# A change to a kernel

A Trainium2 kernel in raw Bass. Each change is traced through the code before it is run; then its result is given, and at the end why.

## The inputs

The reference program's inputs, by name, type and shape:

~~~text
x: float32 [4, 512, 256]
ctx_1024: float32 [4, 512, 256]
mask_Bx1xS2_ik0: int32 [4, 1, 512]
mask_BxSxS2_ik0: int32 [4, 512, 512]
L0_attn_Wq: float32 [256, 256]
L0_attn_bq: float32 [256]
L0_attn_Wk: float32 [256, 256]
L0_attn_bk: float32 [256]
L0_attn_Wv: float32 [256, 256]
L0_attn_bv: float32 [256]
L0_xattn_Wq: float32 [256, 256]
L0_xattn_bq: float32 [256]
L0_xattn_Wk: float32 [256, 256]
L0_xattn_bk: float32 [256]
L0_xattn_Wv: float32 [256, 256]
L0_xattn_bv: float32 [256]
L0_ffn_Wr: float32 [256, 8]
L0_ffn_br: float32 [8]
L0_ffn_W1: float32 [8, 256, 512]
L0_ffn_b1: float32 [8, 512]
L0_ffn_W2: float32 [8, 512, 256]
L0_ffn_b2: float32 [8, 256]
L1_attn_Wq: float32 [256, 256]
L1_attn_Wk: float32 [256, 256]
L1_attn_Wv: float32 [256, 256]
L1_attn_Wo: float32 [256, 256]
L1_xattn_Wq: float32 [256, 256]
L1_xattn_bq: float32 [256]
L1_xattn_Wk: float32 [256, 256]
L1_xattn_bk: float32 [256]
L1_xattn_Wv: float32 [256, 256]
L1_xattn_bv: float32 [256]
L1_xattn_Wo: float32 [256, 256]
L1_xattn_bo: float32 [256]
L1_ffn_Wqkv: float32 [6, 256, 3072]
L1_ffn_q_scale: float32 [6, 64]
L1_ffn_k_scale: float32 [6, 64]
L1_ffn_Wo: float32 [6, 1024, 256]
L1_ffn_ln_g: float32 [6, 256]
L1_ffn_ln_b: float32 [6, 256]
L1_ffn_W1: float32 [6, 256, 1364]
L1_ffn_b1: float32 [6, 1364]
L1_ffn_W2: float32 [6, 682, 256]
L1_ffn_b2: float32 [6, 256]
~~~

## The kernel

This version passes the check below. Parts that the changes do not touch are left out, as marked.

~~~python
from contextlib import ExitStack, contextmanager
import concourse.bass as bass
from concourse import mybir
P = 128
F32 = mybir.dt.float32
ALU = mybir.AluOpType
ACT = mybir.ActivationFunctionType
AX = mybir.AxisListType
PSUM_BANKS = 8
BANK = 512
LOWEST = -3.0e38
LN_EPS = 1e-5
MASKED = -1.0e30
class Psum:
    def __init__(self, shared, first=0):
        self.first = first
# ... lines 17 to 20 left out
        assert key not in self.bank, key
# ... lines 22 to 25 left out
    def ap(self, key):
        return self.tensor[:, self.bank[key], :]
    def sem_filled(self, key):
        return self.filled[self.bank[key]]
    def sem_drained(self, key):
        return self.drained[self.bank[key]]
# ... lines 32 to 39 left out
    def count(self, key, it):
        return self.start(key, it) + self.number[key]
class MlpStageWeights:
    def __init__(self, nc, ctx, shared, w, tabs):
        L, D, QKV = w["Wqkv"].shape
        INNER, HID, TB, DH = QKV // 3, w["W2"].shape[1], 4, 64
        KC, OC, HC = D // P, INNER // P, -(-HID // P)
        HREM = HID - (HC - 1) * P
        def sb(name, shape):
            return ctx.enter_context(nc.sbuf_tensor("f_" + name, shape, F32, side="right"))
        def sem(name):
            return shared["sems"].enter_context(nc.semaphore("f_" + name))
        self.source, self.tabs, self.HC, self.HREM, self.HID = w, tabs, HC, HREM, HID
# ... lines 53 to 56 left out
        self.b1a = sb("b1a", [P, HC])
        self.b1g = sb("b1g", [P, HC])
# ... lines 59 to 72 stand in the diff
        _, KC, _ = self.wqkv.shape
        D = self.wo.shape[2]
        self.w1 = ctx.enter_context(nc.sbuf_tensor("f_w1", [P, KC, 2 * self.HID], F32))
        self.w2 = ctx.enter_context(nc.sbuf_tensor("f_w2", [P, self.HC, D], F32))
# ... lines 77 to 94 left out
def stage_l1_ffn(nc, shared, weights, before):
    ident, x_all = shared["ident"], shared["x"]
    w = weights.source
    L, D, QKV = w["Wqkv"].shape
    INNER = QKV // 3
    HID = w["W2"].shape[1]
    H, DH = 16, 64
    WINDOW = 64
    TB = 4
    NB = x_all.shape[1] // TB
# ... lines 105 to 108 left out
    HALF = INNER // 2
    G = H // 4
    QK_SCALE = 8.0
    with ExitStack() as ctx:
        def sb(name, shape):
            return ctx.enter_context(nc.sbuf_tensor("f_" + name, shape, F32))
        def sem(name):
            return shared["sems"].enter_context(nc.semaphore("f_" + name))
        tab = sb("tab", [P, TB, 4, DH])
# ... lines 118 to 120 left out
        qks, rope, band = weights.qks, weights.rope, weights.band
        w_attn, w_wo, w_ffn, consts = weights.w_attn, weights.w_wo, weights.w_ffn, weights.consts
# ... lines 123 to 127 left out
        ss = sb("ss", [P, 2, 4 * 8])
        rn = sb("rn", [P, 2, 4 * 8])
# ... lines 130 to 143 stand in the diff
        xnT = sb("xnT", [P, KC, TB * P])
        stat = sb("stat", [P, TB, 12])
        mv = sb("mv", [P, TB, 2])
        rstd = sb("rstd", [P, 2, TB])
# ... lines 148 to 153 stand in the diff
        xin_ready = sem("xin_ready")
        sq_ready = sem("sq_ready")
# ... lines 156 to 189 left out
        def iteration():
            yield from [("xs",), *project(0, range(6)), ("ln",), ("pow", 0), *project(1, (0, 1)), ("xn",)]
            yield from [("norm", 0), *project(1, range(2, 6)), ("pow", 1), ("tr", 0), ("xnt",)]
            for n in range(N + 3):
# ... lines 194 to 208 left out
                if 3 <= n:
                    yield ("pv", *divmod(n - 3, G))
            yield ("f2", 3)
            yield ("wo", TB - 1)
        ITS = L * NB
        phases = []
        every = list(iteration())
        for steps, first, end in (([("tab",), ("xt",)], -1, 0),
                                  ([step for step in every if step[0] not in MLP], 0, 1), (every, 1, ITS),
                                  ([step for step in every if step[0] in MLP], ITS, ITS + 1)):
            ps = Psum(shared, first)
            ring = {"p": 0, "t": 0}
# ... lines 221 to 227 stand in the diff
                    for i in range(2):
# ... lines 229 to 231 left out
                elif kind in ("qkv", "wo", "f2", "f1"):
# ... lines 233 to 236 left out
            phases.append((steps, ps, first, end))
        @contextmanager
        def each(engine, first, end):
            if end - first == 1:
                yield first
            else:
                with engine.Fori(first, end) as it:
# ... lines 244 to 251 stand in the diff
            return ap.rearrange("p (h d) -> p h d", d=DH)
        block = ctx.enter_context(nc.Block())
        @block.sync
        def _(sp):
            def announce(l, which=("attn", "wo", "ffn")):
                if "attn" in which:
                    sp.wait_ge(w_attn, (l + 1) * 80)
                    sp.sem_inc(attn_weights, NB)
                if "wo" in which:
                    sp.wait_ge(w_wo, (l + 1) * 16)
                    sp.sem_inc(wo_weights, NB)
# ... lines 263 to 271 stand in the diff
                key = [step for step in every if step[0] == "qkv"][-1]
                sp.wait_ge(ps.sem_filled(key), ps.count(key, last))
                weights.load_attn(sp, l)
                key = ("wo", TB - 1)
# ... lines 276 to 285 stand in the diff
            def transposes(key, it, parts):
                pe.wait_ge(ps.sem_drained(key), ps.before(key, it))
                for n, (slot, src) in enumerate(parts):
                    mm = nc.tensor.transpose(ps.ap(key)[:, slot * P:(slot + 1) * P], src, ident[:])
                mm.then_inc(ps.sem_filled(key), 1)
            def wait_drained(key, it):
                pe.wait_ge(ps.sem_drained(key), ps.count(key, it))
            pe.wait_ge(pads, 1)
            for steps, ps, first, end in phases:
                with each(pe, first, end) as it:
                    for step in steps:
# ... lines 297 to 323 left out
                        elif kind == "s":
                            t, g = step[1:]
                            if g % 2 == 0:
                                wait_drained(("tr", t, g // 2), it)
                                wait_drained(("tr", t, 2 + g // 2), it)
# ... lines 329 to 366 stand in the diff
                            t = step[1]
# ... lines 368 to 380 left out
                        elif kind == "f1":
# ... lines 382 to 387 left out
                            for i in (1, 0):
                                key = step + (i,)
                                pe.wait_ge(ps.sem_drained(key), ps.before(key, it))
                                for c in range(KC):
                                    at = i * HID + ch * P
                                    mm = nc.tensor.matmul(ps.ap(key)[0:m, :], w1[:, c, at:at + m], xnT[:, c, :],
                                                          start=c == 0, stop=c == KC - 1)
                                mm.then_inc(ps.sem_filled(key), 1)
                        elif kind == "f2":
                            t = step[1]
                            pe.wait_ge(ps.sem_drained(step), ps.before(step, it))
                            for c in range(HC):
                                if t == 0:
                                    pe.wait_ge(h_ready, mlp_of(it) * HC + c + 1)
                                m = P if c < HC - 1 else HREM
# ... lines 403 to 417 stand in the diff
                act.wait_ge(ps.sem_filled(key), ps.count(key, it))
            act.wait_ge(pads, 1)
            for steps, ps, first, end in phases:
                with each(act, first, end) as it:
                    for step in steps:
                        kind = step[0]
                        if kind == "xt":
                            for c in range(KC):
                                key = ("xt", c)
                                wait_filled(key, it)
                                nc.scalar.copy(xsT[:, c, c:c + TB * P], ps.ap(key)).then_inc(ps.sem_drained(key), 1)
                        elif kind == "qkv":
                            t, i = step[1:]
                            if i < 4 and t >= 2:
                                old = ("tr", t - 2, i)
                                wait_filled(old, it)
# ... lines 434 to 439 left out
                            dst = raw[:, (4 * t + i) % 8, :] if i < 4 else v[:, t, (i - 4) * HALF:(i - 3) * HALF]
                            nc.scalar.copy(dst, ps.ap(step)).then_inc(ps.sem_drained(step), 1)
                        elif kind == "tr":
                            t = step[1]
                            for i in range(4):
                                key = step + (i,)
# ... lines 446 to 465 stand in the diff
                                key = ("o", t, g // 2)
# ... lines 467 to 469 left out
                                nc.scalar.copy(oT[:, 4 * (g // 2):4 * (g // 2) + 4, :],
# ... lines 471 to 490 left out
        @block.vector
        def _(dve):
            def wait_filled(key, it):
                dve.wait_ge(ps.sem_filled(key), ps.count(key, it))
            def wait_drained(key, it):
# ... lines 496 to 507 stand in the diff
                    for step in steps:
                        kind = step[0]
                        if kind == "qkv":
# ... lines 511 to 530 left out
                            nc.vector.tensor_reduce(ss[:, t % 2, 8 * i:8 * i + 8], heads(sq[:, n % 2, :]), AX.X,
                                                    ALU.add).then_inc(ss_ready, 1)
# ... lines 533 to 537 left out
                        elif kind == "norm":
                            t = step[1]
                            dve.wait_ge(rn_ready, it * TB + t + 1)
                            nc.vector.tensor_scalar(rq8[:, t, :], rn[:, t % 2, 0:H], QK_SCALE, None, ALU.mult)
                            for i in range(2, 4):
# ... lines 543 to 545 left out
                                norm = rn[:, t % 2, 8 * i:8 * i + 8].unsqueeze(2).broadcast_to([P, 8, DH])
                                nc.vector.tensor_tensor(k, k, norm, ALU.mult).then_inc(qk_ready, 1)
                        elif kind == "s":
                            t, g = step[1:]
# ... lines 550 to 557 stand in the diff
                                dve.sem_inc(passed, 1)
# ... lines 559 to 567 stand in the diff
                                wait_drained(step + (i,), it)
# ... lines 569 to 576 stand in the diff
                            nc.vector.reciprocal(rs[:, t % 2, 4 * g:4 * g + 4],
                                                 sums[:, t % 2, 4 * g:4 * g + 4]).then_inc(rs_ready, 1)
# ... lines 579 to 585 stand in the diff
                            t = step[1]
                            if t == 0 and first > 0:
                                dve.wait_ge(x1b_ready, mlp_of(it) + 1)
                            wait_filled(step, it)
                            nc.vector.tensor_tensor(x1[:, t, :], ps.ap(step)[:, 0:D],
                                                    x_all[:, it % NB * TB + t, :],
                                                    ALU.add).then_inc(ps.sem_drained(step), 1)
                            if t == TB - 1:
                                wait_drained(step, it)
                                dve.sem_inc(x1_ready, 1)
                        elif kind == "ln":
# ... lines 597 to 603 left out
                            dve.sem_inc(passed, 1)
# ... lines 605 to 608 left out
                            nc.vector.tensor_scalar(rstd[:, 0, :], mv[:, :, 1], LN_EPS, None,
                                                    ALU.add).then_inc(eps_ready, 1)
# ... lines 611 to 618 left out
                        elif kind == "f1":
# ... lines 620 to 626 left out
                            nc.vector.scalar_tensor_tensor(
                                out=hT[0:m, ch, :], in0=ps.ap(step + (0,))[0:m], scalar=b1a[0:m, ch:ch + 1],
                                in1=hT[0:m, ch, :], op0=ALU.add, op1=ALU.mult).then_inc(h_ready, 1)
                            dve.wait_ge(h_ready, f * HC + ch + 1)
                            dve.sem_inc(ps.sem_drained(step + (0,)), 1)
                        elif kind == "f2":
# ... lines 633 to 636 left out
                            nc.vector.tensor_tensor(x_all[:, mlp_of(it) % NB * TB + t, :], ps.ap(step)[:, 0:D],
                                                    xn[:, t, :], ALU.add).then_inc(ps.sem_drained(step), 1)
                            if t == TB - 1:
                                wait_drained(step, it)
                                dve.sem_inc(x_ready, 1)
# ... lines 642 to 648 stand in the diff
            pool.sem_inc(x_ready, NB - 1)
            for steps, ps, first, end in phases:
                with each(pool, first, end) as it:
                    for step in steps:
# ... lines 653 to 656 left out
                        elif kind == "tab":
                            pool.wait_ge(attn_weights, it + 2)
                            for i in range(4):
                                ins = nc.gpsimd.tensor_tensor(tab[:, :, i, :], rope[:, :, i, :],
                                                              qks[:, i:i + 1, :].broadcast_to([P, TB, DH]), ALU.mult)
                            ins.then_inc(tab_ready, 1)
                        elif kind == "qkv":
# ... lines 664 to 669 left out
                            nc.gpsimd.tensor_tensor(q, rot[:, n % 2, 0, :], rot[:, n % 2, 1, :],
                                                    ALU.add).then_inc(rope_done, 1)
# ... lines 672 to 681 left out
                        elif kind == "xnt":
                            for c in range(KC):
                                key = step + (c,)
                                pool.wait_ge(ps.sem_filled(key), ps.count(key, it))
                            pool.wait_ge(ffn_weights, mlp_of(it) + 1)
                            nc.gpsimd.tensor_tensor(xn[:], x1[:], b2[:].unsqueeze(1).broadcast_to([P, TB, D]),
                                                    ALU.add).then_inc(x1b_ready, 1)
class Norm:
    def __init__(self, nc, shared, ctx, stage, y):
        self.nc, self.y, self.x_all, self.half_pow = nc, y, shared["x"], shared["half_pow"]
        self.tiles = y.shape[1]
        def sb(name, shape):
            return ctx.enter_context(nc.sbuf_tensor(f"{stage}_{name}", shape, F32))
        def sem(name):
            return shared["sems"].enter_context(nc.semaphore(f"{stage}_{name}"))
# ... lines 697 to 705 left out
    def vector(self, dve, it):
# ... lines 707 to 711 left out
        dve.sem_inc(self.passed, 1)
# ... lines 713 to 716 left out
        nc.vector.tensor_scalar(self.rstd[:, 0, :], self.mv[:, :, 1], LN_EPS, None, ALU.add).then_inc(self.eps_ready, 1)
# ... lines 718 to 726 left out
def stage_wide_attention(nc, shared, stage, w, rope, cross):
    ident, x_all = shared["ident"], shared["x"]
    D = x_all.shape[2]
    TB = 4
    NB = x_all.shape[1] // TB
    S = TB * P
    KC = D // P
    scale = float(D) ** -0.5 if cross else 128.0 ** -0.5
    with ExitStack() as ctx:
        def sb(name, shape, dt=F32):
            return ctx.enter_context(nc.sbuf_tensor(f"{stage}_{name}", shape, dt))
        def sem(name):
            return shared["sems"].enter_context(nc.semaphore(f"{stage}_{name}"))
        ps = Psum(shared)
# ... lines 741 to 743 left out
        qT = sb("qT", [P, KC, S])
        kT = sb("kT", [P, KC, S])
        v = sb("v", [P, TB, D])
        prob = sb("prob", [P, 2, S])
        pT = sb("pT", [P, 2, S])
# ... lines 749 to 782 left out
        steps += [("pt", TB - 1), ("pv", TB - 1), ("ln",)]
        banks = {"xt": (0, 1), "q": (2, 3), "k": (0, 1), "v": (2, 3)}
        for step in steps:
# ... lines 786 to 791 left out
            elif kind == "pt":
                ps.fill(step, 0 + step[1] % 2)
            elif kind == "pv":
                ps.fill(step, 6 + step[1] % 2)
        ps.finish(shared, NB)
        block = ctx.enter_context(nc.Block())
        @block.sync
        def _(sp):
            if not cross:
                return
            with sp.Fori(0, NB) as it:
# ... lines 803 to 806 left out
        @block.tensor
        def _(pe):
            def empty(key, it):
                pe.wait_ge(ps.sem_drained(key), ps.before(key, it))
            def drained(key, it):
                pe.wait_ge(ps.sem_drained(key), ps.count(key, it))
# ... lines 813 to 837 left out
                                mm = nc.tensor.matmul(ps.ap(key), w["W" + kind][:, c, e * P:(e + 1) * P],
                                                      (xT if kind == "q" else srcT)[:, c, :],
                                                      start=c == 0, stop=c == KC - 1)
# ... lines 841 to 922 left out
        def _(dve):
# ... lines 924 to 941 left out
            with dve.Fori(0, NB) as it:
                for step in steps:
                    kind = step[0]
                    if kind in ("q", "k"):
                        dst = qT if kind == "q" else kT
# ... lines 947 to 1002 left out
        def _(pool):
            pool.wait_ge(w["landed"], w["loads"])
            with pool.Fori(0, NB) as it:
# ... lines 1006 to 1008 left out
                for c in range(KC):
                    key = ("xt", c)
                    pool.wait_ge(ps.sem_filled(key), ps.count(key, it))
                nc.gpsimd.tensor_tensor(xb[:], xin[:], w["bv"][:].unsqueeze(1).broadcast_to([P, TB, D]),
                                        ALU.add).then_inc(xb_ready, 1)
                norm.gpsimd(pool, it)
def stage_moe(nc, shared, w):
    ident, x_all = shared["ident"], shared["x"]
    D = x_all.shape[2]
    TB = 4
    NB = x_all.shape[1] // TB
    S = TB * P
    KC = D // P
    E = w["Wr"].shape[2]
    HID = w["W1"].shape[3]
    HC = HID // P
    TOP_K = 2
    with ExitStack() as ctx:
        def sb(name, shape):
            return ctx.enter_context(nc.sbuf_tensor(f"m_{name}", shape, F32))
        def sem(name):
            return shared["sems"].enter_context(nc.semaphore(f"m_{name}"))
        ps = Psum(shared)
# ... lines 1032 to 1060 left out
        for step in steps:
# ... lines 1062 to 1071 left out
                ring["h"] += 1
            elif kind in ("o", "b2"):
                ps.fill(step, (6, 7, 2, 3)[ring["o"] % 4])
                ring["o"] += 1
        ps.finish(shared, NB)
        block = ctx.enter_context(nc.Block())
        @block.tensor
        def _(pe):
            def empty(key, it):
                pe.wait_ge(ps.sem_drained(key), ps.before(key, it))
            def drained(key, it):
                pe.wait_ge(ps.sem_drained(key), ps.count(key, it))
            pe.wait_ge(w["landed"], w["loads"])
            with pe.Fori(0, NB) as it:
# ... lines 1086 to 1136 left out
        def _(act):
            def filled(key, it):
                act.wait_ge(ps.sem_filled(key), ps.count(key, it))
            act.wait_ge(w["landed"], w["loads"])
            with act.Fori(0, NB) as it:
                for step in steps:
                    kind = step[0]
                    if kind == "xin":
                        key = ("b2", TB - 1)
                        act.wait_ge(ps.sem_drained(key), ps.last_time(key, it))
                        nc.scalar.copy(xin[:], x_all[:, bass.ds(it * TB, TB), :]).then_inc(xin_ready, 1)
                    elif kind == "xt":
                        for c in range(KC):
                            filled(step + (c,), it)
                            nc.scalar.copy(xT[:, c, :], ps.ap(step + (c,))).then_inc(ps.sem_drained(step + (c,)), 1)
# ... lines 1152 to 1232 left out
def stage_head_attention(nc, shared, stage, w, cross, preload=None):
    ident, x_all = shared["ident"], shared["x"]
    D = x_all.shape[2]
    TB = 4
    NB = x_all.shape[1] // TB
    S = TB * P
    KC = D // P
    H, DH, ROWS = 16, 16, 32
    HPC = P // ROWS
    QC = H // HPC
    scale = float(DH) ** -0.5
    with ExitStack() as ctx:
        def sb(name, shape, dt=F32):
            return ctx.enter_context(nc.sbuf_tensor(f"{stage}_{name}", shape, dt))
        def sem(name):
            return shared["sems"].enter_context(nc.semaphore(f"{stage}_{name}"))
        xin = sb("xin", [P, TB, D])
        xT = sb("xT", [P, KC, S])
        qT = sb("qT", [P, H, S])
        kT = sb("kT", [P, QC, S])
        v = sb("v", [P, TB, H, ROWS])
        prob = sb("prob", [P, 4, S])
        pT = sb("pT", [P, 2 * HPC, S])
# ... lines 1256 to 1312 left out
        phases = []
        for steps, first, end in ((project_next(), -1, 0), (list(batch(False, True)), 0, 1),
# ... lines 1315 to 1338 left out
            phases.append((steps, ps, first, end))
        @contextmanager
        def each(engine, first, end):
            if end - first == 1:
                yield first
            else:
                with engine.Fori(first, end) as it:
                    yield it
        def keys(t):
            return S if cross else (t + 1) * P
        block = ctx.enter_context(nc.Block())
        @block.sync
        def _(sp):
            if preload:
                preload(sp)
# ... lines 1354 to 1359 left out
            with sp.Fori(1, NB) as b:
                sp.wait_ge(mask_ready, b)
                load(b)
        @block.tensor
        def _(pe):
            def empty(key, it):
                pe.wait_ge(ps.sem_drained(key), ps.before(key, it))
            def drained(key, it):
                pe.wait_ge(ps.sem_drained(key), ps.count(key, it))
            pe.wait_ge(w["landed"], w["loads"])
            for steps, ps, first, end in phases:
                with each(pe, first, end) as it:
                    for step in steps:
# ... lines 1373 to 1390 left out
                                mm = nc.tensor.matmul(ps.ap(step), w["W" + kind][:, c, e * P:(e + 1) * P],
                                                      (xT if kind == "q" else srcT)[:, c, :],
                                                      start=c == 0, stop=c == KC - 1)
# ... lines 1394 to 1424 left out
                        elif kind == "pv":
# ... lines 1426 to 1428 left out
                            okey = ("o", t)
                            if g == 0:
                                empty(okey, it)
                            for k in range(keys(t) // P):
                                for j in range(HPC):
                                    rows = slice(j * ROWS, (j + 1) * ROWS)
# ... lines 1435 to 1461 left out
        def copy_queries(waits, eng, ps, step, it):
# ... lines 1463 to 1466 left out
            for j in range(HPC):
                rows = slice(j * ROWS, (j + 1) * ROWS)
                out, src = qT[rows, HPC * e + j, :], ps.ap(step)[rows]
# ... lines 1470 to 1482 left out
        def _(act):
# ... lines 1484 to 1486 left out
            for steps, ps, first, end in phases:
                with each(act, first, end) as it:
                    for step in steps:
# ... lines 1490 to 1505 left out
                        elif kind == "s":
# ... lines 1507 to 1509 left out
                            pr = prob[:, n % 4, 0:keys(t)]
# ... lines 1511 to 1524 left out
        def _(dve):
# ... lines 1526 to 1530 left out
            for steps, ps, first, end in phases:
                with each(dve, first, end) as it:
                    for step in steps:
# ... lines 1534 to 1536 left out
                        elif kind == "v":
                            for i in range(2):
# ... lines 1539 to 1541 left out
                                src = ps.ap(key).rearrange("p (t h d) -> p t h d", t=2, d=DH)
# ... lines 1543 to 1618 left out
def mk_decoder(nc, ins, out):
    B, S, D = ins["x"].shape
    TILES = B * S // P
    scratch = nc.dram_tensor("x_before_mlp", [P, TILES, D], F32, kind="Internal").ap()
    with ExitStack() as ctx:
        def sb(c, name, shape, dt=F32):
            return c.enter_context(nc.sbuf_tensor(name, shape, dt))
# ... lines 1626 to 1630 left out
        landed = {n: ctx.enter_context(nc.semaphore("landed_" + n)) for n in ("x", "a0", "x0", "moe", "a1", "x1")}
        shared["sems"] = ctx
        for n in ("filled", "drained"):
            shared[n] = [ctx.enter_context(nc.semaphore(f"bank{b}_{n}")) for b in range(PSUM_BANKS)]
        shared["contents"] = [8] * PSUM_BANKS
        made = ctx.enter_context(nc.semaphore("made"))
        with ExitStack() as attention:
# ... lines 1638 to 1677 left out
            E, _, HID = ins["L0_ffn_W1"].shape
# ... lines 1679 to 1684 left out
            moe["W1"] = weight("moe", "W1", [P, E, KC, HID], ins["L0_ffn_W1"].rearrange("e (c p) n -> p e c n", p=P))
            moe["W2"] = weight("moe", "W2", [P, E, HID // P, D],
                               ins["L0_ffn_W2"].rearrange("e (c p) n -> p e c n", p=P))
            for st, d in (("a0", a0), ("x0", x0), ("moe", moe), ("a1", a1), ("x1", x1)):
                d["landed"], d["loads"] = landed[st], 16 * sum(1 for s, _, _ in loads if s == st)
            with nc.Block() as block:
                @block.sync
                def _(sp):
                    sp.dma_start(ident[:], ins["ident"]).then_inc(landed["x"], 16)
                    sp.dma_start(x_all[:], ins["x"].rearrange("b (t p) d -> p (b t) d", p=P)
                                 ).then_inc(landed["x"], 16)
                    for st, dst, src in sorted(loads, key=lambda load: ORDER.index(load[0])):
                        sp.dma_start(dst, src).then_inc(landed[st], 16)
                    sp.wait_ge(landed["x"], 32)
                @block.vector
                def _(dve):
                    for bank in range(PSUM_BANKS):
                        dve.sem_inc(shared["filled"][bank], 8)
                        dve.sem_inc(shared["drained"][bank], 8)
# ... lines 1704 to 1716 left out
def stage_final(nc, shared, scratch, out):
    x_all = shared["x"]
    _, TILES, D = x_all.shape
    TB = 4
    NB = TILES // TB
    with ExitStack() as ctx:
        x_old = ctx.enter_context(nc.sbuf_tensor("x_old", [P, TILES, D], F32))
        y = ctx.enter_context(nc.sbuf_tensor("z_y", [P, TILES, D], F32))
        norm = Norm(nc, shared, ctx, "z", y)
        old_landed = ctx.enter_context(nc.semaphore("z_old_landed"))
        summed = ctx.enter_context(nc.semaphore("z_summed"))
        stored = ctx.enter_context(nc.semaphore("z_stored"))
        out_v = out.rearrange("b (t p) d -> p (b t) d", p=P)
        with nc.Block() as block:
            @block.sync
            def _(sp):
                sp.dma_start(x_old[:], scratch).then_inc(old_landed, 16)
                sp.wait_ge(norm.x_ready, 1)
                sp.dma_start(out_v, x_all[:]).then_inc(stored, 16)
                sp.wait_ge(stored, 16)
            @block.vector
            def _(dve):
                dve.wait_ge(old_landed, 16)
                nc.vector.tensor_tensor(y[:], x_old[:], x_all[:], ALU.add).then_inc(summed, 1)
                dve.wait_ge(summed, 1)
                norm.vector(dve, 0)
            @block.gpsimd
            def _(pool):
                norm.gpsimd(pool, 0)
def tables():
    import numpy as np
    f32 = np.float32
    S, D, E, DH = 512, 256, 8, 64
# ... lines 1750 to 1758 left out
    t["causal"] = tiled(np.where(k > q, -1e10, 0.0))
    t["before"] = np.where(np.arange(E)[None] < np.arange(E)[:, None], 1.0, 0.0)
    half = np.arange(0, DH, 2, dtype=f32)
    freq = (f32(1.0) / f32(10000.0) ** (half / f32(DH))).astype(f32)
    ang = np.concatenate([pos[:, None] * freq[None]] * 2, -1).astype(f32)
    base = ((half + f32(0.4 * DH)) / f32(1.4 * DH)).astype(f32)
    power = ((pos - S // 2) / 32).astype(f32)
    sc = (base[None] ** power[:, None]).astype(f32)
    sc = np.concatenate([sc, sc], -1)
    sign = np.where(np.arange(DH) < DH // 2, -1, 1).astype(f32)
    cos, sin = np.cos(ang), np.sin(ang) * sign
    inv_sc = (f32(1.0) / sc).astype(f32)
    t["rope"] = np.stack([cos * sc, sin * sc, cos * inv_sc, sin * inv_sc], 1).reshape(S // P, P, 4, DH).transpose(
        1, 0, 2, 3)
    p, j = np.arange(P)[:, None], np.arange(2 * P)[None]
    near = (P + p - j >= 0) & (P + p - j <= 64)
    t["band"] = np.stack([np.where(near & (j >= P), 0.0, -1e30), np.where(near, 0.0, -1e30)], 1)
    return {n: np.ascontiguousarray(a, dtype=f32) for n, a in t.items()}
def lay_out(inputs):
    import numpy as np
    a = {n: np.asarray(v) for n, v in inputs.items()}
# ... lines 1780 to 1782 left out
    def columns(v, chunks):
        out = np.zeros(v.shape[:-1] + (chunks * P,), v.dtype)
        out[..., :v.shape[-1]] = v
        return out.reshape(v.shape[:-1] + (chunks, P)).swapaxes(-1, -2)
    def spaced(v):
        out = np.zeros(v.shape[:-1] + (D // 16, 32), v.dtype)
# ... lines 1789 to 1834 left out
~~~

## The check

Each version is built for the chip and then run in the instruction-level simulator with its race detector on. The run must end, and the outputs must be finite and agree with the reference within bounds. A version can fail by a data race, a semaphore race, a deadlock, NaN or inf, wrong values, a read of memory that it has not written, or a refusal by the build. The simulator fills memory that was never written with NaN and refuses most reads of bytes that still belong to an earlier tile.

## Change 1, to the kernel above

~~~diff
--- before.py
+++ after.py
@@ -59,14 +59,17 @@
         self.b2 = sb("b2", [P, D])
         self.qks = sb("qks", [P, 4, DH])
         self.rope = sb("rope", [P, TB, 4, DH])
-        self.band = sb("band", [P, 2, 2 * P])
+        self.band = sb("band", [P, 2, P])
         self.w_attn = sem("w_attn")
         self.w_wo = sem("w_wo")
         self.w_ffn = sem("w_ffn")
         self.consts = sem("consts")
     def load_first(self, sp):
         sp.dma_start(self.rope[:], self.tabs["rope"]).then_inc(self.consts, 16)
-        sp.dma_start(self.band[:], self.tabs["band"]).then_inc(self.consts, 16)
+        band, W = self.tabs["band"], P // 2
+        sp.dma_start(self.band[0:W, :, 0:W], band[0:W, :, P:P + W]).then_inc(self.consts, 16)
+        sp.dma_start(self.band[0:W, :, W:P], band[0:W, :, W:P]).then_inc(self.consts, 16)
+        sp.dma_start(self.band[W:P], band[W:P, :, P:2 * P]).then_inc(self.consts, 16)
         self.load_attn(sp, 0)
         self.load_wo(sp, 0)
     def place_mlp(self, nc, ctx):
@@ -130,14 +133,15 @@
         half_pow = sb("half_pow", [P, 4 * 8])
         rq8 = sb("rq8", [P, TB, H])
         qT = sb("qT", [P, H // 2, P])
-        kT = sb("kT", [P, H // 2, (TB + 1) * P])
+        kT = sb("kT", [P, H // 2, TB * P])
         v = sb("v", [P, TB, INNER])
-        prob = sb("prob", [P, 12, 2 * P])
+        v_near = sb("v_near", [P, TB, INNER])
+        prob = sb("prob", [P, 12, P])
         mx = sb("mx", [P, 2, H])
         nb = sb("nb", [P, 2, H])
         sums = sb("sums", [P, 2, H])
         rs = sb("rs", [P, 2, H])
-        pT = sb("pT", [P, 4, BANK])
+        pT = sb("pT", [P, 2, BANK])
         oT = sb("oT", [P, OC, P])
         xs = sb("xs", [P, TB, P])
         xn = sb("xn", [P, TB, D])
@@ -148,6 +152,8 @@
         x1 = sb("x1", [P, TB, D])
         hT = sb("hT", [P, HC, TB * P])
         pads = sem("pads")
+        near_ready = [sem(f"near_ready{t}") for t in range(TB)]
+        scores_clear = sem("scores_clear")
         saved = sem("saved")
         passed = sem("passed")
         tab_ready = sem("tab_ready")
@@ -221,7 +227,7 @@
             for step in steps:
                 kind = step[0]
                 if kind in ("xt", "tr", "xnt", "pt"):
-                    for i in range(4 if kind == "tr" else 2):
+                    for i in range({"tr": 4, "pt": 1}.get(kind, 2)):
                         ps.fill(step + (i,), 2 + ring["t"] % 2)
                         ring["t"] += 1
                 elif kind == "s":
@@ -244,8 +250,14 @@
                     yield it
         def mlp_of(it):
             return it - 1
-        def unseen(t):
-            return P - WINDOW if t else P
+        W = WINDOW
+        def key_blocks(ap, t, half):
+            blocks = ap.rearrange("p (k j) -> p k j", j=W)
+            if half:
+                return blocks[:, 2 * t:2 * t + 2, :]
+            if t:
+                return blocks[:, 2 * t - 1:2 * t + 1, :][:, ::-1, :]
+            return blocks[:, 0:2 * TB:2 * TB - 1, :]
         NQ = 4 * TB
         NG = G * TB
         def heads(ap):
@@ -263,9 +275,18 @@
                 if "ffn" in which:
                     sp.wait_ge(w_ffn, (l + 1) * 128)
                     sp.sem_inc(ffn_weights, NB)
+            def copy_near(ps, it):
+                for t in range(TB):
+                    key = ("qkv", t, 5)
+                    sp.wait_ge(ps.sem_drained(key), ps.count(key, it))
+                    sp.dma_start(v_near[0:W, t, :], v[0:W, t, :]).then_inc(near_ready[t], 16)
+                    if t + 1 < TB:
+                        sp.dma_start(v_near[W:P, t + 1, :], v[W:P, t, :]).then_inc(near_ready[t + 1], 16)
             weights.load_ffn(sp, 0)
             sp.dma_start(before, x_all[:]).then_inc(saved, 16)
             announce(0)
+            for it in range(NB):
+                copy_near(phases[min(it, 1) + 1][1], it)
             ps = phases[2][1]
             with sp.Fori(1, L) as l:
                 last = l * NB - 1
@@ -276,10 +297,13 @@
                 sp.wait_ge(ps.sem_filled(key), ps.count(key, last))
                 weights.load_wo(sp, l)
                 announce(l, ("attn", "wo"))
+                copy_near(ps, l * NB)
                 key = ("f2", TB - 1)
                 sp.wait_ge(ps.sem_drained(key), ps.count(key, last + 1))
                 weights.load_ffn(sp, l)
                 announce(l, ("ffn",))
+                for b in range(1, NB):
+                    copy_near(ps, l * NB + b)
             sp.sem_inc(attn_weights, 1)
         @block.tensor
         def _(pe):
@@ -329,38 +353,44 @@
                             for i in range(2):
                                 key = step + (i,)
                                 pe.wait_ge(ps.sem_drained(key), ps.before(key, it))
-                                rows = slice(i * DH, (i + 1) * DH)
-                                for n in range(2):
-                                    mm = nc.tensor.matmul(ps.ap(key)[:, n * 2 * P + unseen(t):(n + 1) * 2 * P],
-                                                          qT[rows, 2 * g + n, :],
-                                                          kT[rows, 2 * g + n, t * P + unseen(t):(t + 2) * P],
-                                                          start=True, stop=True)
-                                mm.then_inc(ps.sem_filled(key), 1)
+                            pe.sem_inc(scores_clear, 1)
+                            for n in range(2):
+                                for half in range(2):
+                                    for i in range(2):
+                                        key = step + (i,)
+                                        rows = slice(i * DH, (i + 1) * DH)
+                                        asks = slice(half * W, (half + 1) * W)
+                                        mm = nc.tensor.matmul(ps.ap(key)[asks, n * P:(n + 1) * P],
+                                                              qT[rows, 2 * g + n, asks],
+                                                              key_blocks(kT[rows, 2 * g + n, :], t, half),
+                                                              start=True, stop=True)
+                                        if n == half == 1:
+                                            mm.then_inc(ps.sem_filled(key), 1)
                         elif kind == "pt":
                             t, g = step[1:]
                             pe.wait_ge(prob_ready, it * NG + t * G + g + 1)
-                            for i in range(2):
-                                parts = [(2 * n + k, prob[:, (4 * (t * G + g) + 2 * i + n) % 12, k * P:(k + 1) * P])
-                                         for n in range(2) for k in range(2) if t or k]
-                                transposes(step + (i,), it, parts)
+                            transposes(step + (0,), it, [(n, prob[:, (4 * (t * G + g) + n) % 12, :])
+                                                         for n in range(4)])
                         elif kind == "pv":
                             t, g = step[1:]
                             okey = ("o", t, g // 2)
                             if g % 2 == 0:
                                 pe.wait_ge(ps.sem_drained(okey), ps.before(okey, it))
+                            if g == 0:
+                                pe.wait_ge(near_ready[t], (it + 1) * (32 if t else 16))
+                            wait_drained(("pt", t, g, 0), it)
                             for i in range(2):
-                                wait_drained(("pt", t, g, i), it)
                                 pair = 2 * g + i
-                                slot = (2 * (t * G + g) + i) % 4
-                                for k in range(2):
+                                for half in range(2):
                                     for n in range(2):
                                         h = 2 * pair + n
-                                        if t or k:
-                                            mm = nc.tensor.matmul(
-                                                ps.ap(okey)[n * DH:(n + 1) * DH, pair % 4 * P:(pair % 4 + 1) * P],
-                                                v[:, t - 1 + k, h * DH:(h + 1) * DH],
-                                                pT[:, slot, (2 * n + k) * P:(2 * n + k + 1) * P],
-                                                start=(k == 0 or t == 0), stop=k == 1, skip_group_check=True)
+                                        at = (2 * i + n) * P + half * W
+                                        mm = nc.tensor.matmul(
+                                            ps.ap(okey)[n * DH:(n + 1) * DH,
+                                                        pair % 4 * P + half * W:pair % 4 * P + (half + 1) * W],
+                                            (v if half else v_near)[:, t, h * DH:(h + 1) * DH],
+                                            pT[:, (t * G + g) % 2, at:at + W],
+                                            start=True, stop=True, skip_group_check=True)
                             if g % 2 == 1:
                                 mm.then_inc(ps.sem_filled(okey), 1)
                         elif kind == "wo":
@@ -403,15 +433,11 @@
                                 mm = nc.tensor.matmul(ps.ap(step)[:, 0:D], hT[0:m, c, t * P:(t + 1) * P],
                                                       w2[0:m, c, :], start=c == 0, stop=c == HC - 1)
                             mm.then_inc(ps.sem_filled(step), 1)
-        def evacuate_probs(eng, copy, ps, step, it, i):
+        def evacuate_probs(eng, copy, ps, step, it):
             t, g = step[1:]
-            n = t * G + g
-            key = step + (i,)
+            key = step + (0,)
             eng.wait_ge(ps.sem_filled(key), ps.count(key, it))
-            first = 0 if t else 1
-            src = ps.ap(key).rearrange("p (n k q) -> p n k q", n=2, k=2)[:, :, first:2, :]
-            dst = pT[:, (2 * n + i) % 4, :].rearrange("p (n k q) -> p n k q", n=2, k=2)[:, :, first:2, :]
-            copy(dst, src).then_inc(ps.sem_drained(key), 1)
+            copy(pT[:, (t * G + g) % 2, :], ps.ap(key)).then_inc(ps.sem_drained(key), 1)
         @block.scalar
         def _(act):
             def wait_filled(key, it):
@@ -446,20 +472,20 @@
                                 wait_filled(key, it)
                                 src = ps.ap(key).rearrange("p (n q) -> p n q", q=P)
                                 n = 4 * (i % 2)
-                                dst = qT[:, n:n + 4, :] if i < 2 else kT[:, n:n + 4, (t + 1) * P:(t + 2) * P]
+                                dst = qT[:, n:n + 4, :] if i < 2 else kT[:, n:n + 4, t * P:(t + 1) * P]
                                 nc.scalar.copy(dst, src).then_inc(ps.sem_drained(key), 1)
                         elif kind == "e":
                             t, g = step[1:]
                             act.wait_ge(nb_ready, it * NG + t * G + g + 1)
                             for n in range(4):
                                 h = 4 * g + n
-                                pr = prob[:, (4 * (t * G + g) + n) % 12, unseen(t):]
+                                pr = prob[:, (4 * (t * G + g) + n) % 12, :]
                                 ex = nc.scalar.activation(pr, pr, ACT.Exp, bias=nb[:, t % 2, h:h + 1],
                                                           scale=rq8[:, t, h:h + 1],
                                                           accum_out=sums[:, t % 2, h:h + 1])
                             ex.then_inc(exp_ready, 1)
-                        elif kind == "pt":
-                            evacuate_probs(act, nc.scalar.copy, ps, step, it, 0)
+                        elif kind == "pt" and step[2] % 2 == 0:
+                            evacuate_probs(act, nc.scalar.copy, ps, step, it)
                         elif kind == "pv":
                             t, g = step[1:]
                             if g % 2 == 1:
@@ -496,12 +522,12 @@
                 dve.wait_ge(ps.sem_drained(key), ps.count(key, it))
             def evac(out, in_):
                 return nc.vector.tensor_copy(out, in_)
-            nc.vector.memset(kT[:, :, 0:P], 0.0)
-            nc.vector.memset(prob[:, :, 0:P - WINDOW], 0.0)
+            nc.vector.memset(kT[:, :, (TB - 1) * P:TB * P], 0.0)
+            nc.vector.memset(v_near[:, 0, :], 0.0)
             nc.vector.memset(xsT[:, 1, 0:1], 0.0)
             nc.vector.memset(xs[0:1, 0, :], 0.0)
             nc.vector.memset(half_pow[:], -0.5).then_inc(pads, 1)
-            dve.wait_ge(consts, 32)
+            dve.wait_ge(consts, 64)
             dve.wait_ge(saved, 16)
             for steps, ps, first, end in phases:
                 with each(dve, first, end) as it:
@@ -550,8 +576,7 @@
                             n = t * G + g
                             if n >= 3:
                                 old = ("pt", (n - 3) // G, (n - 3) % G)
-                                for i in range(2):
-                                    wait_filled(old + (i,), it)
+                                wait_filled(old + (0,), it)
                             for i in range(2):
                                 key = step + (i,)
                                 wait_filled(key, it)
@@ -559,9 +584,9 @@
                                 for j in range(2):
                                     h = 4 * g + 2 * j + i
                                     red = nc.vector.tensor_tensor_reduce(
-                                        prob[:, (4 * n + 2 * j + i) % 12, unseen(t):],
-                                        ps.ap(key)[:, j * 2 * P + unseen(t):(j + 1) * 2 * P],
-                                        band[:, min(t, 1), unseen(t):], 1.0, LOWEST, ALU.add, ALU.max,
+                                        prob[:, (4 * n + 2 * j + i) % 12, :],
+                                        ps.ap(key)[:, j * P:(j + 1) * P],
+                                        band[:, min(t, 1), :], 1.0, LOWEST, ALU.add, ALU.max,
                                         mx[:, t % 2, h:h + 1])
                                 red.then_inc(ps.sem_drained(key), 1)
                             for i in range(2):
@@ -569,8 +594,8 @@
                             nc.vector.scalar_tensor_tensor(
                                 out=nb[:, t % 2, 4 * g:4 * g + 4], in0=mx[:, t % 2, 4 * g:4 * g + 4], scalar=-1.0,
                                 in1=rq8[:, t, 4 * g:4 * g + 4], op0=ALU.mult, op1=ALU.mult).then_inc(nb_ready, 1)
-                        elif kind == "pt":
-                            evacuate_probs(dve, evac, ps, step, it, 1)
+                        elif kind == "pt" and step[2] % 2 == 1:
+                            evacuate_probs(dve, evac, ps, step, it)
                         elif kind == "r":
                             t, g = step[1:]
                             dve.wait_ge(exp_ready, it * NG + t * G + g + 1)
@@ -579,7 +604,7 @@
                             dve.wait_ge(rs_ready, it * NG + t * G + g + 1)
                             for n in range(4):
                                 h = 4 * g + n
-                                pr = prob[:, (4 * (t * G + g) + n) % 12, unseen(t):]
+                                pr = prob[:, (4 * (t * G + g) + n) % 12, :]
                                 ins = nc.vector.tensor_scalar(pr, pr, rs[:, t % 2, h:h + 1], None, ALU.mult)
                             ins.then_inc(prob_ready, 1)
                         elif kind == "wo":
@@ -642,7 +667,7 @@
         @block.gpsimd
         def _(pool):
             pool.wait_ge(pads, 1)
-            pool.wait_ge(consts, 32)
+            pool.wait_ge(consts, 64)
             def copy_x(it):
                 nc.gpsimd.tensor_copy(xin[:], x_all[:, bass.ds(it % NB * TB, TB), :]).then_inc(xin_ready, 1)
             copy_x(0)
~~~

### Trace

1. The hunks, in order.
- `band` shrinks to `[P, 2, P]` and loads by three DMAs on `consts`.
- `kT` loses its leading pad tile. `v_near` `[P, TB, INNER]` is new, `prob` rows halve to 128, and `pT` has 2 slots.
- New semaphores: `near_ready[0..3]` and `scores_clear`.
- A `pt` step fills one bank (2 or 3) instead of two.
- `unseen` is replaced by `key_blocks`.
- SP gains `copy_near`: a prologue of NB calls, then calls inside the layer loop.
- PE `s` makes eight 64-query matmuls, `pt` four transposes, and `pv` eight closed matmuls.
- `evacuate_probs` goes to ACT for even g and to DVE for odd g.
- ACT's `tr` target column moves. `exp`, the reduce and the scaling take full 128-wide rows.
- Memsets change, and the DVE and Pool waits become `consts` 64.

2. Do the bands and keys match? `near` allows j from P+p-64 to P+p. Queries 0..63 therefore need the last 64 keys of the previous tile and the first 64 of their own, and queries 64..127 need only their own tile. For half 0 and t=2, `blocks[:, 3:5][:, ::-1]` gives blocks 4, 3: own keys in columns 0..63, previous ones in 64..127. Band columns 0..W come from `P:P + W` (own), and W..P from `W:P` (previous). Half 1 takes blocks 4, 5 and band `P:2 * P`. All three agree.

3. t=0: `0:8:7` selects blocks 0 and 7. Block 7 is the second half of tile 3's keys, which are zeros at it=0 by `memset(kT[:, :, (TB - 1) * P:TB * P], 0.0)`. Later it holds the previous batch's keys, which are finite. Band row 0 has -1e30 there because j<P, so exp gives 0. The value reaching `pv` is 0 times `v_near[W:P, 0]`, which is memset to zero and never written by a DMA, since `t + 1` starts at 1. No NaN arises.

4. Is block 7 raced? ACT writes it at `tr` 3 after the transposes are filled. PE reads it in s(0,g). The previous batch's write came before, and s(0,0) waits for a later `tr` drained by ACT. Within one batch the order of tr(3) after s(0,3) lies in lines 194 to 208, which are left out. The visible list puts only ("tr",0) before the loop over n. If tr(3) stands later, PE finishes matmuls in program order, as the Trainium skill's TensorE page states, so the fill semaphore covers the reads.

5. Head slots: `s` puts head 4g+2n+i in bank i, column block n. DVE reads block j of key i into slot 4n'+2j+i as h=4g+2j+i. `pt` slot n is head 4g+n. `pv` takes `(2 * i + n) * P` for h=4g+2i+n. All match.

6. PSUM in `s`: i=0 contracts rows 0..63 and i=1 rows 64..127, which are two row tiles. Each writes its own key, and both `before` waits now precede all matmuls. If the two keys shared a bank, the second wait could never be met. The banks are in lines left out (229 to 231). The old code also let the two row tiles run next to each other, and DVE reads both keys before moving on, which fits distinct banks; this is not shown. Column tiles 0 and 64 may share a bank. Every matmul is start and stop in one, so cleared bits cost nothing, and all 128 partitions by 256 columns are written before DVE reads them. The increments sit on the last matmul of each i. `scores_clear` has no waiter, so it blocks nothing.

7. Operands of `s`: out is `[64, 128]`, stationary `[64, 64]`, moving `[64, 2, 64]` with outer step 64, 448 or -64. Partitions start at 0 or 64, legal tile positions. The Trainium skill does not say that a negative outer step is refused for the moving operand. The free counts are equal at 128. A build refusal remains a residual risk.

8. `pv`: half 0 multiplies pT columns 0..63 of a head by `v_near[:, t]`, whose partitions 0..63 are tile t and 64..127 tile t-1. That is the column order of step 2. Half 1 uses `v[:, t]`. The outputs cover 2 x 64 query columns and need no accumulation.

9. `near_ready`: for t=0 one DMA per batch gives 16. For t=1..3 one comes from key t-1 and one from key t, giving 32. PE waits for (it+1)*16 or (it+1)*32, the full sum. Can batch it+1 contribute early? Its DMAs wait for `("qkv", t, 5)` drained, which PE fills only after the previous batch's `pv` and its wait. No early increment is possible.

10. v and `v_near` reuse: ACT rewrites v[:, t] after the next batch's qkv fill, behind PE's waits on `near_ready[t]` and `[t+1]`, so the DMA reads have ended. `v_near` is rewritten only after the same fill, past the old `pv` reads. The memset of `v_near[:, 0]` precedes `pads`; ACT waits for `pads` before it drains anything, and SP waits on ACT. The i=4 half precedes i=5 in ACT's FIFO.

11. Does SP deadlock? Prologue: it=0 takes phases[1], it>=1 phases[2], which matches their `first`. In the layer loop, copy_near(l*NB) stands after attn and wo are announced, and before the wait on `f2` of last+1=l*NB. That batch's MLP uses old ffn weights, already announced. New ffn weights are needed from l*NB+1 and are announced before its copies. The final `sem_inc(attn_weights, 1)` now follows copy_near(ITS-1). Pool's `tab` of that batch needs it, and the copies need only qkv(3,5). At layer ends `tab` already depends on the last qkv and on the last `wo` of the same batch, so the new condition is weaker. No cycle.

12. `prob` reuse: s(n) for n>=3 waits for pt(n-3) filled. Across batches, n=0 rewrites slots 0..3 of group 15 (60 % 12 = 0). DVE evacuated pt(3,3), as g=3 is odd, so it waited for that fill, with groups 13 and 14 earlier on PE. Here the cover holds.

13. `pT` reuse: slot n%2 repeats at distance 2 groups, and the old slots (2n+i)%4 repeated at distance 2 as well. `pv` at n-3 is printed as the tail of the loop body; for `pt` at lag 2 or 3, pv(m-2) precedes pt(m) on PE. Sixteen groups keep the parity. ACT owns slot 0 and DVE slot 1. The lag itself is in left-out lines.

14. Banks 2 and 3: the count is one fill and one drain per `pt`, for either engine. PE's next fill of the bank waits `before`, so the increments of ACT and DVE are ordered. `wait_drained(("pt", t, g, 0))` covers both. v needs no ACT-side wait for odd g, since `near_ready` at g=0 carries qkv(t,5).

15. `consts`: rope 16 plus three band loads is 64, as both visible waits say. Space per partition: +16384 (`v_near`) -4096 (`kT`) -6144 (`prob`) -4096 (`pT`) -1024 (`band`) = +1024 bytes. The total cannot be formed.

16. Weighing: no printed line yields a fault. The riskiest new access is the DMA from v into `v_near` beside PE and ACT. It is closed by `pe.wait_ge(near_ready[t], (it + 1) * (32 if t else 16))` together with SP's wait on the drained qkv. What remains is the reversed access pattern, the small growth and the hidden `s` banks. The forecast is a pass.

Verdict before the run: it passes the check (chance of passing: 83 in 100).

### Result

The version passed the check. It also gave the right result on a Trainium2 chip.

## Why change 1 passed

A near version failed with a semaphore race:

~~~text
SemaphoreRace: PE (I-13569) waits for semaphore $214 f_near_ready >= 32, which can be met by SP (I-13176) (incremented it to 16), SP (I-13177) (incremented it to 32) and also by SP (I-13182) (incremented it to 80), SP (I-13183) (incremented it to 96): on hardware the wait may pass after either.
~~~

From that version to this one (the hunks that bear on the fault; 10 others are left out):

~~~diff
--- before.py
+++ after.py
@@ -150,5 +153,6 @@
         hT = sb("hT", [P, HC, TB * P])
         pads = sem("pads")
-        near_ready = sem("near_ready")
+        near_ready = [sem(f"near_ready{t}") for t in range(TB)]
+        scores_clear = sem("scores_clear")
         saved = sem("saved")
         passed = sem("passed")
@@ -257,8 +261,7 @@
         NQ = 4 * TB
         NG = G * TB
-        NNEAR = 2 * TB - 1
         def heads(ap):
             return ap.rearrange("p (h d) -> p h d", d=DH)
-        block = ctx.enter_context((print("SBUF left", nc.sbuf_bytes_remaining() if callable(nc.sbuf_bytes_remaining) else nc.sbuf_bytes_remaining), nc.Block())[1])
+        block = ctx.enter_context(nc.Block())
         @block.sync
         def _(sp):
@@ -277,7 +280,7 @@
                     key = ("qkv", t, 5)
                     sp.wait_ge(ps.sem_drained(key), ps.count(key, it))
-                    sp.dma_start(v_near[0:W, t, :], v[0:W, t, :]).then_inc(near_ready, 16)
+                    sp.dma_start(v_near[0:W, t, :], v[0:W, t, :]).then_inc(near_ready[t], 16)
                     if t + 1 < TB:
-                        sp.dma_start(v_near[W:P, t + 1, :], v[W:P, t, :]).then_inc(near_ready, 16)
+                        sp.dma_start(v_near[W:P, t + 1, :], v[W:P, t, :]).then_inc(near_ready[t + 1], 16)
             weights.load_ffn(sp, 0)
             sp.dma_start(before, x_all[:]).then_inc(saved, 16)
@@ -374,5 +378,5 @@
                                 pe.wait_ge(ps.sem_drained(okey), ps.before(okey, it))
                             if g == 0:
-                                pe.wait_ge(near_ready, (it * NNEAR + min(2 * (t + 1), NNEAR)) * 16)
+                                pe.wait_ge(near_ready[t], (it + 1) * (32 if t else 16))
                             wait_drained(("pt", t, g, 0), it)
                             for i in range(2):
~~~

The easiest break was PE reading `v_near` before its copy landed. SP issues seven copies per batch without waiting for one to finish. The near version counted them all on one `near_ready`. At it=0, t=0 PE waited for (0 + min(2, 7)) * 16 = 32. The first two copies supply that total, I-13176 (16) and I-13177 (32). The message says that I-13182 (80) and I-13183 (96) can meet it as well; by count these are likely the two copies of t=2.

The Trainium skill's DMA page says that engines finish independently, so a later DMA's partial increments can fill an earlier wait when both share a semaphore. The rule comes from that page and the message agrees.

Here `near_ready[t]` receives only the copies that pv at t reads: 16 for t=0, 16 + 16 for the others. `pe.wait_ge(near_ready[t], (it + 1) * (32 if t else 16))` asks for the full sum, so both must have landed. Next-batch copies cannot help early: SP first waits for `("qkv", t, 5)` drained, and PE fills that after this batch's wait. This version passed the check and the chip. The near version's stale read on a chip is not run.

The trace in hindsight. Step 9 decided it: it counts one copy for t=0 and two for t=1..3, asks whether batch it+1 can contribute early, and closes that by PE's program order. Step 10 closes the reuse of `v` and `v_near`. The recount of step 15 gives 16384 - 15360 = +1024 bytes, and step 12's 60 % 12 = 0 holds. Steps 4, 6 and 13 rested partly on left-out lines (the place of tr(3), the banks of the `s` keys, the `pt` lag). The result settles that the build accepts the reversed key pattern, that space suffices, and that the check finds no fault in those hidden places.

To carry over. When DMAs in flight together feed different reads, check that each wait counts the DMAs that its read needs, that the threshold is the full sum of what it counts, and that every other increment of its semaphore, the next round's included, is ordered after the wait or after the increments that the wait counted.
